# A change to a kernel

A Trainium2 kernel in raw Bass. Each change is traced through the code before it is run; then its result is given, and at the end why.

## The inputs

From the reference program:

~~~python
kernel_name = 'mk_hybrid_d1_jaxref_r8_972ff3'
~~~

The reference program's inputs, by name, type and shape:

~~~text
L0_attn_a_query: float32 [4, 512, 128]
L0_attn_a_W_qkv: float32 [384, 128]
L0_attn_a_b_qkv: float32 [384]
L0_attn_a_W_out: float32 [128, 128]
L0_attn_a_b_out: float32 [128]
L0_attn_a_weight_q: float32 [16, 3, 8]
L0_attn_a_weight_v: float32 [16, 3, 8]
L0_attn_b_Wq: float32 [128, 128]
L0_attn_b_bq: float32 [128]
L0_attn_b_Wk: float32 [128, 128]
L0_attn_b_bk: float32 [128]
L0_attn_b_Wv: float32 [128, 128]
L0_attn_b_bv: float32 [128]
L0_attn_b_Wo: float32 [128, 128]
L0_attn_b_bo: float32 [128]
L0_attn_b_Ws: float32 [16, 128]
L0_attn_b_bs: float32 [16]
L0_ffn_Wg: float32 [128, 8]
L0_ffn_W1: float32 [8, 128, 256]
L0_ffn_W2: float32 [8, 256, 128]
~~~

## The kernel

This version passes the check below. Parts that the changes do not touch are left out, as marked.

~~~python
from contextlib import ExitStack
import concourse.bass as bass
from concourse import mybir
F32 = mybir.dt.float32
F16 = mybir.dt.float16
BF16 = mybir.dt.bfloat16
ALU = mybir.AluOpType
ACT = mybir.ActivationFunctionType
AX_X = mybir.AxisListType.X
P = 128
B, L, D = 4, 512, 128
T = L // P
H, DH = 16, 8
GROUPS, HG = 4, 4
E, HID = 8, 256
HALVES = HID // P
N_GLOBAL = 64
K_TOP = L // 4
# ... lines 19 to 30 left out
UNITS = HG * T + HG + HG // 2
# ... lines 32 to 36 left out
NG = B * GROUPS
class Steps:
    def __init__(self, eng, sem):
        self.eng, self.sem, self.n = eng, sem, 0
    def link(self, ins):
        self.n += 1
        ins.then_inc(self.sem, 1)
        self.eng.wait_ge(self.sem, self.n)
# ... lines 45 to 64 left out
FIRST_ROUNDS = {(2, 4): 1, (2, 5): 1, (2, 6): 2, (3, 0): 2, (3, 1): 2, (3, 2): 2, (3, 3): 2, (3, 4): 1, (3, 5): 2, (3, 6): 1}
FIRST_SCORES = {(3, 4): range(0, 3), (3, 5): range(3, 6), (3, 6): range(6, 9), (3, 7): range(9, 12)}
# ... lines 67 to 72 stand in the diff
    for g in range(NG):
        order += [("qk", g + 2)] * (g + 2 < NG)
# ... lines 75 to 80 stand in the diff
    order += [("norm", NG - 1)] + [("tail", B - 1, k) for k in range(4)]
    uses = {}
    for u in order:
        uses[u] = len(uses)
# ... lines 85 to 90 stand in the diff
    with ctx:
        def sb(name, shape, dt=F32):
            return ctx.enter_context(nc.sbuf_tensor(name, shape, dt))
# ... lines 94 to 97 left out
        HAAR = sb("HAAR", [P, P])
        HINV = sb("HINV", [P, P])
# ... lines 100 to 116 stand in the diff
        IOTA = sb("IOTA", [P, P], BF16)
        TIE = sb("TIE", [P, E, E])
# ... lines 119 to 123 left out
        X = sb("X", [P, B * T, D])
        XNT_ALL = sb("XNT_ALL", [P, B * L])
# ... lines 126 to 132 stand in the diff
        RSTD = {n: sb(f"RSTD_{n}", [P, T]) for n in "agct"}
        XN = {n: sb(f"XN_{n}", [P, T, D]) for n in "agct"}
        XB = [sb(f"XB{n}", [P, T, D]) for n in range(2)]
        HXT = sb("HXT", [P, L])
        QS = sb("QS", [P, L])
        VS = sb("VS", [P, L])
        PR = sb("PR", [P, L])
        CS = sb("CS", [P, L])
        GM = sb("GM", [P, T])
        GL = sb("GL", [P, T, E])
        GE = sb("GE", [P, T, E])
        GP = sb("GP", [P, T, E])
        GT = sb("GT", [P, T, E, E])
        GQ = sb("GQ", [P, T, E, E])
        GR = sb("GR", [P, T, E])
# ... lines 148 to 156 left out
        VGZ = [sb(f"VGZ{n}", [P, H, SLOT]) for n in range(2)]
        OH = [sb(f"OH{n}", [P, HG, T, P], BF16) for n in range(2)]
# ... lines 159 to 167 stand in the diff
        RELU = PT[0:4]
        HID_T = [PT[4:6], PT[6:8]]
# ... lines 170 to 178 stand in the diff
        OUT_BANK = BANK[0]
# ... lines 180 to 185 stand in the diff
            g_mv g_rstd g_xn g_t g_t_s g_logit g_sub g_exp g_comb
            c_mv c_rstd c_xn c_t c_t_s c_qkv c_stored
# ... lines 188 to 197 stand in the diff
        def spread_done(g):
            return 16 * HG * (g // 2 + 1)
        def full(*use):
            return USES[use] + 1
        def free(*use):
            return USES[use]
        def seq(b):
            return slice(b * T, (b + 1) * T)
        def cols(b, t=None):
# ... lines 207 to 212 stand in the diff
            return BANK[6] if w == 0 else BANK[1]
        def sel_columns(w):
# ... lines 215 to 219 left out
        def _(sp):
            sp.dma_start(X[:, seq(0), :], x[:, seq(0), :]).then_inc(S["x0_in"], 16)
            for dst, src in ((HAAR[:, :], haar), (WQV[:, :], w_qv),
                             (CHAN[:, :], chan), (ROW[:, :], rows), (WOUT[:, :], w_out),
                             (HINV[:, :], haar_inv), (IDENT[:, :], ident), (WG[:, :], w_gate),
                             (TIE[:, :, :], tie)):
# ... lines 226 to 236 stand in the diff
                    sp.dma_start(KZ[g % 3][i][r, lo:hi], KALL[g % 2][r, lo:hi]).then_inc(done, 16)
            for g in range(NG):
                sp.wait_ge(S["misc_free"], free("qk", g) + 1)
                sp.wait_ge(S["heads_zero"], 3)
# ... lines 241 to 249 stand in the diff
            steps = Steps(pool, S["pool_step"])
            link = steps.link
            def rstd(n, b):
                pool.wait_ge(S[n + "_mv"], b + 1)
                link(nc.gpsimd.tensor_scalar(VE[n][:, :], MV[n][:, :, 1], LN_EPS, None, ALU.add))
                nc.gpsimd.tensor_tensor(RSTD[n][:, :], VE[n][:, :], HALF[:, :], ALU.pow).then_inc(S[n + "_rstd"], 1)
# ... lines 256 to 274 left out
                nc.gpsimd.tensor_tensor(kst[:, :, :, DH:2 * DH], k, kst[:, :, :, 0:DH], ALU.subtract).then_inc(S["stack"], 1)
            def values(b):
# ... lines 277 to 288 left out
                pair = vgz[:, :, :].rearrange("p (m two) c -> p m two c", two=2)
                link(nc.gpsimd.tensor_copy(pair[0:64, :, 0, 2 * PART:2 * PART + DH], even))
                nc.gpsimd.tensor_copy(pair[64:128, :, 1, 2 * PART:2 * PART + DH], odd).then_inc(S["stack_v"], 1)
                pool.wait_ge(S["stack_v"], b + 1)
            def onehot(g):
                if g >= 2:
                    pool.wait_ge(S["misc_full"], full("kv", g - 2))
# ... lines 296 to 300 left out
            def attended(g):
                pool.wait_ge(S["misc_free"], free("norm", g) + 1)
                link(nc.gpsimd.tensor_tensor(SUM2[:, :, :], NRM[:, :, 0, :], NRM[:, :, 1, :], ALU.add))
                c = g % GROUPS * HG * DH
                o = AT[:, :, c:c + HG * DH].rearrange("p t (i d) -> p t i d", i=HG)
# ... lines 306 to 311 stand in the diff
            pool.wait_ge(S["x0_in"], 16)
# ... lines 313 to 320 left out
            for v32, vgz in zip(V32, VGZ):
                nc.gpsimd.memset(v32[:, :, :, DH:DH + 1], 1.0)
                pair = vgz[:, :, :].rearrange("p (m two) c -> p m two c", two=2)
# ... lines 324 to 351 left out
            for g in range(NG):
# ... lines 353 to 357 left out
                if g == SEL_GROUP:
                    attended(g - 1)
                    pool.wait_ge(S["misc_free"], free("pos") + 1)
# ... lines 361 to 364 left out
                if g % GROUPS == 0 and 2 <= b + 1 < B:
# ... lines 366 to 373 stand in the diff
                if s == 0:
                    act.wait_ge(S["a_haar"], a + 1)
                    nc.scalar.copy(HXT[:, :], A_BANK[0][:, :]).then_inc(S["a_haar_s"], 1)
                elif s == 1:
                    for n, dst in enumerate((QS, VS)):
                        act.wait_ge(S["a_qv"], 2 * a + n + 1)
                        src = A_BANK[1 + n][:, :].rearrange("p (t c) -> p t c", t=T)
# ... lines 381 to 383 left out
                        nc.scalar.copy(dv[:, :, c:P], src[:, :, c:P]).then_inc(S["a_qv_s"], 1)
# ... lines 385 to 393 left out
            def c_step(s, c):
                if s == 2:
                    act.wait_ge(S["c_t"], c + 1)
                    bank = C_BANK if c < B - 1 else BANK[0]
                    nc.scalar.copy(XNT_ALL[:, cols(c)], bank[:, :]).then_inc(S["c_t_s"], 1)
# ... lines 399 to 404 left out
            def tail(b, k):
                if k == 0:
                    act.wait_ge(S["misc_full"], full("tail", b, 0))
                    nc.scalar.activation(ATT[:, :], MISC[:, :], ACT.Copy, scale=1.0 / 3.0).then_inc(S["misc_free"], 1)
# ... lines 409 to 414 stand in the diff
            def ffn(f, beside):
                s = F[f]
                def hidden(n):
                    for hh in range(HALVES):
                        u = n * HALVES + hh
                        act.wait_ge(s["up"], u + 1)
                        if n >= 2:
                            act.wait_ge(s["square_act" if hh else "square"], n - 1)
                        nc.scalar.activation(RELU[u % 4][:, :], UP_BANK[hh][:, :], ACT.Relu).then_inc(s["relu"], 1)
                    if n >= 2:
                        act.wait_ge(s["down"], n - 1)
                    act.wait_ge(s["relu"], u)
                    nc.scalar.activation(HID_T[n % 2][0][:, :], RELU[(u - 1) % 4][:, :], ACT.Square).then_inc(s["square"], 1)
                    act.wait_ge(s["relu"], u + 1)
                    nc.scalar.activation(HID_T[n % 2][1][:, :], RELU[u % 4][:, :], ACT.Square).then_inc(s["square_act"], 1)
                hidden(0)
                for n in range(B * E):
                    if n + 1 < B * E:
                        hidden(n + 1)
                    beside(*divmod(n, E))
            def zero(dst):
# ... lines 436 to 441 stand in the diff
            zero(V32[0][:].rearrange("p t h c -> p (t h c)"))
# ... lines 443 to 452 left out
            def queries_qk(g):
                act.wait_ge(S["misc_full"], full("qk", g))
# ... lines 455 to 487 left out
            def probability(g, u):
# ... lines 489 to 493 left out
                lo, hi = key_range(r) if r < T else (0, T)
# ... lines 495 to 514 left out
            for g in range(NG):
                b = g // GROUPS + 1
                for u in range(UNITS):
# ... lines 518 to 534 left out
                    if u == TAIL_AT + 1:
                        for k in tail_in(g):
                            tail(g // GROUPS - 1, k)
                    if u == AGAIN_AT and g + 1 < NG:
# ... lines 539 to 550 stand in the diff
            link = steps.link
            def stats(n, b):
# ... lines 553 to 557 left out
                last.then_inc(S[n + "_mv"], 1)
            def normalize(n, b, to=None):
# ... lines 560 to 573 stand in the diff
                link(nc.vector.tensor_tensor(GP[:, :, :], GE[:, :, :], GM[:, :].unsqueeze(2).to_broadcast([P, T, E]), ALU.mult))
                mine = GP[:, :, :].unsqueeze(3).to_broadcast([P, T, E, E])
                other = GP[:, :, :].unsqueeze(2).to_broadcast([P, T, E, E])
                nc.vector.tensor_tensor(GT[:, :, :, :], other, mine, ALU.is_gt)
                link(nc.vector.tensor_tensor(GQ[:, :, :, :], other, mine, ALU.is_equal))
                link(nc.vector.tensor_tensor(GQ[:, :, :, :], GQ[:, :, :, :], TIE[:, :, :].unsqueeze(1).to_broadcast([P, T, E, E]), ALU.mult))
                link(nc.vector.tensor_tensor(GT[:, :, :, :], GT[:, :, :, :], GQ[:, :, :, :], ALU.add))
                link(nc.vector.reduce_sum(GR[:, :, :], GT[:, :, :, :], AX_X))
                link(nc.vector.scalar_tensor_tensor(out=GL[:, :, :], in0=GR[:, :, :], scalar=2.0, in1=GP[:, :, :],
                                                    op0=ALU.is_lt, op1=ALU.mult))
# ... lines 584 to 591 stand in the diff
                    q, v, pr = (z[:, :].rearrange("p (t c) -> p t c", t=T) for z in (QS, VS, PR))
# ... lines 593 to 599 left out
                elif s == 3:
                    dve.wait_ge(S["a_back"], a + 1)
                    dve.wait_ge(S["a_xb"], a + 1)
                    nc.vector.tensor_tensor(X[:, seq(a), :], A_BANK[1][:, :].rearrange("p (t d) -> p t d", t=T),
                                            XB[a % 2][:, :, :], ALU.add).then_inc(S["a_x1"], 1)
# ... lines 605 to 613 left out
            def c_step(s, c):
# ... lines 615 to 624 left out
                elif s == 3 + T:
                    dve.wait_ge(S["c_qkv"], (c + 1) * (T + 1))
                    nc.vector.tensor_tensor(VG[64:128, c, :], c_bank(c, T)[64:128, 0:D], ROW[64:128, 3 * D:4 * D],
                                            ALU.add).then_inc(S["c_stored"], 1)
            def tail(b, k):
                if k == 1:
                    dve.wait_ge(S["misc_full"], full("tail", b, 1))
                    dve.wait_ge(S["t_xb"], b + 1)
                    nc.vector.tensor_tensor(X[:, seq(b), :], MISC[:, :].rearrange("p (t d) -> p t d", t=T), XB[b % 2][:, :, :],
                                            ALU.add).then_inc(S["misc_free"], 1)
                    dve.wait_ge(S["misc_free"], free("tail", b, 1) + 1)
                    stats("t", b)
                elif k == 2:
                    normalize("t", b)
# ... lines 639 to 644 stand in the diff
                s = F[f]
                for n in range(B * E):
                    b, e = divmod(n, E)
                    before(b, e)
                    dve.wait_ge(s["down"], n + 1)
                    if e:
                        dve.wait_ge(s["acc"], n)
                    for t in range(T):
                        xt = X[:, b * T + t, :]
                        last = nc.vector.scalar_tensor_tensor(out=xt, in0=DOWN_BANK[n % 2][:, t * P:(t + 1) * P],
                                                              scalar=COMB[:, b * T + t, e:e + 1], in1=xt,
                                                              op0=ALU.mult, op1=ALU.add)
                    last.then_inc(s["acc"], 1)
                    after(b, e)
            taken = [0, 0]
            def rounds(w, halves):
                sc, sw, m8 = SC[0:ROWS_SEL, :], SW[0:ROWS_SEL, :], M8[0:ROWS_SEL, :]
                for n in range(taken[w], taken[w] + halves):
                    if n == 0:
                        dve.wait_ge(S["sel_score_s"], w + 1)
                    src = sc if n < 2 else sw
# ... lines 666 to 686 left out
            def maximum(g, w):
# ... lines 688 to 691 left out
                if t < T:
                    lo, hi = key_range(t)
# ... lines 694 to 742 left out
            def first_after(b, e):
                if b + 2 < B and e == 5:
# ... lines 745 to 750 stand in the diff
                    mask(0)
            ffn(0, first_before, first_after)
            c_step(0, B - 1)
            dve.wait_ge(S["sel_t"], 1)
            marks(BANK[1]).then_inc(S["sel_t_s"], 1)
            maxima(range(12, 14))
            dve.wait_ge(S["sel_pos"], 1)
            places(0, BANK[2]).then_inc(S["sel_done"], 1)
# ... lines 759 to 776 left out
            for g in range(NG):
                b = g // GROUPS - 1
                for u in range(UNITS):
                    maxima(scored_beside(g, u))
                    if (g, u) in MORE_ROUNDS:
# ... lines 782 to 787 stand in the diff
                    if (g, u) == (SEL_GROUP, POS_AT + 1):
                        dve.wait_ge(S["misc_full"], full("pos"))
                        places(1, MISC).then_inc(S["misc_free"], 1)
# ... lines 791 to 798 left out
                    if u == TAIL_AT + 1:
                        for k in tail_in(g):
                            if k != 2:
# ... lines 802 to 818 stand in the diff
            def transposes(dst, src):
                for t in range(T):
                    last = nc.tensor.transpose(dst[:, t * P:(t + 1) * P], src[:, t, :], IDENT[:, :])
                return last
# ... lines 823 to 876 left out
            def tail(b, k):
                pe.wait_ge(S["misc_free"], free("tail", b, k))
                if k == 0:
                    pe.wait_ge(S["att_done"], (b + 1) * GROUPS)
                    last = transposes(MISC, AT)
                elif k == 1:
                    for t in range(T):
# ... lines 884 to 893 stand in the diff
                    last = nc.tensor.transpose(dst[:, t * P:(t + 1) * P], src[:, t, c:c + HG, :].rearrange("p h c -> p (h c)"),
                                               IDH[:, :])
                return last
            def transpose_qk(g):
                pe.wait_ge(S["stack"], g // GROUPS + 1)
                pe.wait_ge(S["misc_free"], free("qk", g))
                transpose_stack(MISC16[:, 0:L], QST[g // GROUPS % 2], g)
                transpose_stack(MISC16[:, L:2 * L], KST[g // GROUPS % 2], g).then_inc(S["misc_full"], 1)
            def ffn(f, beside, next_batch):
                s = F[f]
                def up(n):
                    b, e = divmod(n, E)
                    for hh in range(HALVES):
                        u = n * HALVES + hh
                        if n:
                            pe.wait_ge(s["relu"], u - 1)
                        mm(UP_BANK[hh][:, :], W1[:, e, hh * P:(hh + 1) * P], XNT_ALL[:, cols(b)],
                           start=True, stop=True).then_inc(s["up"], 1)
# ... lines 912 to 954 left out
            def p1(g, w):
# ... lines 956 to 961 left out
                if t < T:
# ... lines 963 to 965 left out
                    lo, hi = key_range(t)
                    last = mm(bank[:, 0:(hi - lo) * P], q[:, t * P:(t + 1) * P], k[:, lo * P:hi * P], start=True, stop=True)
                else:
                    if w == HG * T + HG:
                        pe.wait_ge(TOP_KEYS_IN[g % 2], spread_done(g))
                    first, n = (KS0, K_TOP) if t == T else (KG0, N_GLOBAL)
# ... lines 972 to 974 left out
            def p2(g, r, n):
# ... lines 976 to 979 left out
                if r < T:
                    lo, hi = key_range(r)
                    first = True
                    for side, q in ((0, r - 1), (1, r + 1)):
                        if lo <= q < hi:
                            mm(bank[:, (q - lo) * P:(q - lo + 1) * P], IDB[:, :], BANDK[:, side, :],
                               start=first, stop=False, skip_group_check=True)
                            first = False
# ... lines 988 to 996 left out
            def pv(g, r):
                count = HG // 2 if r == T + 1 else HG
# ... lines 999 to 1098 left out
            for g in range(NG):
                for u in range(UNITS):
# ... lines 1101 to 1112 left out
                    if (g, u) == (SEL_GROUP, SEL_AT):
                        pe.wait_ge(S["sel_mask"], 2)
                        pe.wait_ge(S["misc_free"], free("sel"))
# ... lines 1116 to 1121 stand in the diff
                    if u == KV_AT and g + 2 < NG:
                        gather_kv(g + 2)
                    if u == TAIL_AT:
                        for k in tail_in(g):
                            tail(g // GROUPS - 1, k)
# ... lines 1127 to 1142 stand in the diff
    from concourse.bass_utils import run_bass_kernel_spmd
    a = {n: np.asarray(v) for n, v in inputs.items()}
    A, M, W = "L0_attn_a_", "L0_attn_b_", "L0_ffn_"
# ... lines 1146 to 1158 left out
    row = np.concatenate([a[A + "b_out"], a[M + "bq"], a[M + "bk"], a[M + "bv"], a[M + "bo"]])
# ... lines 1160 to 1162 left out
    for level, first in ((3, 0), (3, 16), (2, 32), (1, 64)):
# ... lines 1164 to 1197 left out
~~~

## The check

Each version is built for the chip and then run in the instruction-level simulator with its race detector on. The run must end, and the outputs must be finite and agree with the reference within bounds. A version can fail by a data race, a semaphore race, a deadlock, NaN or inf, wrong values, a read of memory that it has not written, or a refusal by the build. The simulator fills memory that was never written with NaN and refuses most reads of bytes that still belong to an earlier tile. The race detector takes semaphore waits and drains, with what follows from them, as order. Queue order serves between TensorE's matmuls and transposes, except in the row-tile case below; on another engine it does not order a compute instruction's write after an earlier compute instruction's read, whatever the distance. It also counts as data races, when nothing orders them, two engines on one PSUM bank and 32-partition quadrant, reads included; two matmuls from different row tiles of one tiling mode into one bank and quadrant; and two Pool instructions in which different Q7 cores both read or both write the same 16 partitions, the cores being counted from each operand's start partition. A wait on an engine's compute instruction covers its earlier compute instructions. Most reads of SBUF or PSUM bytes last written under another tensor's name are refused, padding included.

## Change 1, to the kernel above

~~~diff
--- before.py
+++ after.py
@@ -67,6 +67,18 @@
 ZERO_AT = {(0, 3): (1, 0), (0, 4): (1, 1), (0, 7): (1, 2), (1, 0): (1, 3), (1, 3): (2, 0), (1, 4): (2, 1), (1, 7): (2, 2),
            (2, 0): (2, 3), (2, 4): (0, 0), (2, 6): (0, 1), (2, 7): (0, 2), (3, 0): (0, 3)}
 MORE_ROUNDS = {(g, u) for g in range(5) for u in range(1, 22, 3)} - {(4, 13), (4, 16), (4, 19)}
+WAVE = 2
+JT = WAVE * T
+NT = (2 * JT * P + E * (P - 1)) // P
+REGION = JT * P
+SLOTS = E * REGION + P
+ROW_W = D + 2
+UNUSED = 4096
+IN_RING, Y_RING = 8, 4
+DENSE = (B - WAVE) * E
+TWO_TILES = 11
+ROUTE_AT, TABLE_AT = 11, 17
+SUM_AT = {14: 0, 15: 1}
 SEL_GROUP, SEL_AT, POS_AT = 5, 7, 11
 def shared_bank_uses():
     order = [("qk", 0), ("qk", 1), ("kv", 0), ("again", 0), ("kv", 1)]
@@ -75,6 +87,7 @@
         order += [("sel",)] * (g == SEL_GROUP)
         order += [("norm", g - 1)] * (g > 0)
         order += [("pos",)] * (g == SEL_GROUP)
+        order += [("route", routed(g))] * (routed(g) is not None)
         order += [("kv", g + 2)] * (g + 2 < NG)
         order += [("tail", g // GROUPS - 1, k) for k in tail_in(g)]
         order += [("again", g + 1)] * (g + 1 < NG)
@@ -85,6 +98,14 @@
     return uses
 def tail_in(g):
     return (g % GROUPS,) if g >= GROUPS else ()
+def routed(g):
+    return g // GROUPS - 2 if g % GROUPS == 0 and g // GROUPS - 2 in range(WAVE) else None
+def tile_steps(m):
+    first = 2 * min(m, TWO_TILES) + max(m - TWO_TILES, 0)
+    count = 2 if m < TWO_TILES else 1
+    return [i for i in range(first, first + count) if i < NT]
+def slot_count(slot):
+    return len(range(slot, NT, Y_RING))
 def build(nc, x, w_qv, w_out, haar, haar_inv, chan, rows, w_gate, w1, w2, w_qkv, w_s, w_o,
           ident, band_q, band_k, tri, iota, tie, kshift, out):
     ctx = ExitStack()
@@ -100,17 +121,19 @@
         CHAN = sb("CHAN", [P, 10])
         ROW = sb("ROW", [P, 5 * D])
         WG = sb("WG", [P, E])
-        W1 = sb("W1", [P, E, HID])
-        W2 = sb("W2", [P, E, HALVES, D])
+        W12 = sb("W12", [P, E + 1, HID + HALVES * D])
+        W1 = W12[:, 0:E, 0:HID]
+        W2 = W12[:, 0:E, HID:].rearrange("p e (h d) -> p e h d", h=HALVES)
         WQKV = sb("WQKV", [P, 3 * D])
         WS = sb("WS", [P, SLOT])
         WO = sb("WO", [P, D])
         IDENT = sb("IDENT", [P, P])
         BANDQ = sb("BANDQ", [P, 3 * P])
         BANDK = sb("BANDK", [P, 2, P], BF16)
-        BANDK32 = sb("BANDK32", [P, 2 * P])
-        TRI32 = sb("TRI32", [P, 2 * P])
-        IOTA32 = sb("IOTA32", [P, P])
+        POS = sb("POS", [P, T, P])
+        BANDK32, TRI32 = (POS[:, 2 * n:2 * n + 2, :].rearrange("p t s -> p (t s)") for n in range(2))
+        SUM2 = sb("SUM2", [P, T * HG, DH])
+        IOTA32 = SUM2[:, :, :].rearrange("p n d -> p (n d)")
         IDB = sb("IDB", [P, P], BF16)
         IDH = sb("IDH", [P, P], F16)
         TRI = sb("TRI", [P, 2, P], BF16)
@@ -126,7 +149,6 @@
         COMB = sb("COMB", [P, B * T, E])
         QKV = sb("QKV", [P, B * T, 3 * D])
         VG = sb("VG", [P, B, D])
-        POS = sb("POS", [P, T, P])
         STAT = {n: sb(f"STAT_{n}", [P, T, 6]) for n in "agct"}
         MV = {n: sb(f"MV_{n}", [P, T, 2]) for n in "agct"}
         VE = {n: sb(f"VE_{n}", [P, T]) for n in "agct"}
@@ -159,9 +181,9 @@
         QT1 = [sb(f"QT1{n}", [P, L], F16) for n in range(2)]
         QT2 = [sb(f"QT2{n}", [P, L], F16) for n in range(2)]
         KALL = [sb(f"KALL{n}", [P, KW], F16) for n in range(2)]
+        KZ_LATER = [[sb(f"KZ{n}{i}", [P, L]) for i in range(HG)] for n in "BC"]
         KZ = [[r[:, :].bitcast(F16) for r in (QS, VS, PR, HXT)],
-              [sb(f"KZB{i}", [P, L])[:, :].bitcast(F16) for i in range(HG)],
-              [sb(f"KZC{i}", [P, L])[:, :].bitcast(F16) for i in range(HG)]]
+              *([r[:, :].bitcast(F16) for r in later] for later in KZ_LATER)]
         VSEL = [sb(f"VSEL{n}", [P, HG, SLOT]) for n in range(3)]
         JUNK = [XN[n][:, :, :].rearrange("p t d -> p (t d)") for n in "ac"]
         PT = [sb(f"PT{n}", [P, L]) for n in range(PT_RING)]
@@ -170,9 +192,34 @@
         OS = sb("OS", [P, L])
         RD = sb("RD", [P, T * HG, 3])
         NRM = sb("NRM", [P, T * HG, 3, DH])
-        SUM2 = sb("SUM2", [P, T * HG, DH])
         AT = sb("AT", [P, T, D])
         ATT = CS
+        U32 = mybir.dt.uint32
+        MSK = sb("MSK", [P, JT, E], BF16)
+        IDX = sb("IDX", [P, 2, JT], U32)
+        IDY = sb("IDY", [P, Y_RING], U32)
+        PIDX = sb("PIDX", [P, 1])
+        EBASE = sb("EBASE", [P, E])
+        K128 = sb("K128", [P, JT])
+        TILEI = sb("TILEI", [P, NT])
+        TABLE = sb("TABLE", [P, NT], mybir.dt.int32)
+        small = XN["g"][:, :, :].rearrange("p t d -> p (t d)")
+        GW, GK, GS = (small[:, n * T * E:(n + 1) * T * E].rearrange("p (t e) -> p t e", t=T) for n in range(3))
+        NTE, FIRST, LAST, COUNT = (small[:, P + n * E:P + (n + 1) * E] for n in range(4))
+        TE, TS = (small[:, 2 * P + n * NT:2 * P + (n + 1) * NT] for n in range(2))
+        QKV_A, QKV_B = (QKV[:, n * JT:(n + 1) * JT, :].rearrange("p n c -> p (n c)") for n in range(2))
+        XROW = QKV_A[:, 0:2 * JT * ROW_W].rearrange("p (k j c) -> p k j c", k=2, j=JT)
+        QKV_A = QKV_A[:, 2 * JT * ROW_W:]
+        YST = [QKV_A[:, n * D:(n + 1) * D] for n in range(Y_RING)]
+        XTS = [QKV_A[:, (Y_RING + n) * P:(Y_RING + n + 1) * P] for n in range(2)]
+        XT_IN = [QKV_B[:, n * ROW_W:(n + 1) * ROW_W] for n in range(IN_RING)]
+        QKV_B = QKV_B[:, IN_RING * ROW_W:]
+        TR = [QKV_B[:, n * HID:(n + 1) * HID] for n in range(2)]
+        TH = [QKV_B[:, (2 + n) * HID:(3 + n) * HID] for n in range(2)]
+        WST = [*KZ_LATER[0], *KZ_LATER[1]]
+        YB = [[r[:, :].rearrange("p (t d) -> p t d", t=T) for r in pair] for pair in ((QS, VS), (PR, HXT))]
+        XS = nc.dram_tensor("xs", [SLOTS, ROW_W], F32)
+        YT = nc.dram_tensor("yt", [2 * JT * P, D], F32)
         BANK = [ctx.enter_context(nc.psum_tensor(f"BANK{n}", [P, 512], F32)) for n in range(8)]
         UP_BANK, DOWN_BANK = BANK[0:2], BANK[2:4]
         A_BANK, C_BANK = BANK[4:7], BANK[7]
@@ -180,6 +227,7 @@
         P2_BANK = BANK[1:4]
         P1_BANK = BANK[4:7]
         MISC = BANK[7]
+        T_BANK, U_BANK, D_BANK = BANK[4], BANK[5:7], BANK[3]
         MISC16 = MISC[:, :].bitcast(F16)
         names = """x0_in x_in first_in rest_in bias_ready consts_ready
             a_mv a_rstd a_xn a_haar a_haar_s a_qv a_qv_s a_prod a_coef a_coef_s a_back a_xb a_x1
@@ -188,10 +236,16 @@
             sel_score sel_score_s sel_mask sel_t sel_t_s sel_pos sel_done
             zero_ready act_zero1 act_zero2 heads_zero keys_in0 keys_in1 top_keys_in0 top_keys_in1 stack stack_hi value_hi stack_v onehot onehot_dve p1_done max_done
             misc_full misc_free p2_done exp_done pv_done out_s att_done
+            g_twice r_mask r_idx r_table zeroed scattered
+            tile_in0 tile_in1 tile_in2 tile_in3 tile_in4 tile_in5 tile_in6 tile_in7 tile_t tile_xt tile_up tile_relu tile_sq tile_down tile_y
+            y_out0 y_out1 y_out2 y_out3 y_in0 y_in1 x_sum
             t_xb t_mv t_rstd t_xn t_exp t_comb stored dve_step pool_step""".split()
         S = {n: sem(n) for n in names}
         F = [{n: sem(f"ffn{f}_{n}") for n in ("up", "relu", "square", "square_act", "down", "acc")}
              for f in range(2)]
+        TILE_IN = [S[f"tile_in{n}"] for n in range(IN_RING)]
+        Y_OUT = [S[f"y_out{n}"] for n in range(Y_RING)]
+        Y_IN = [S["y_in0"], S["y_in1"]]
         KEYS_IN = [S["keys_in0"], S["keys_in1"]]
         TOP_KEYS_IN = [S["top_keys_in0"], S["top_keys_in1"]]
         USES = shared_bank_uses()
@@ -207,6 +261,8 @@
             return slice(b * L, (b + 1) * L) if t is None else slice(b * L + t * P, b * L + (t + 1) * P)
         def c_bank(c, t):
             return C_BANK if c < B - 1 else BANK[3 if t % 2 == 0 else 0]
+        def t_norm(b, t):
+            return XROW[:, 0, b * T + t, 0:D] if b < WAVE else XN["t"][:, t, :]
         def c_norm(c):
             return XN["c"] if c < B - 1 else XN["t"]
         def score_bank(w):
@@ -226,11 +282,15 @@
                 sp.dma_start(dst, src).then_inc(S["first_in"], 16)
             for b in range(1, B):
                 sp.dma_start(X[:, seq(b), :], x[:, seq(b), :]).then_inc(S["x_in"], 16)
-            for dst, src in ((W1[:, :, :], w1), (W2[:, :, :, :], w2), (WQKV[:, :], w_qkv),
+            for dst, src in ((W1, w1), (W2, w2), (WQKV[:, :], w_qkv),
                              (BANDK32[:, :], band_k), (TRI32[:, :], tri), (IOTA32[:, :], iota),
                              (WS[:, :], w_s), (WO[:, :], w_o), (BANDQ[:, :], band_q),
                              (KSH[:, :], kshift)):
                 sp.dma_start(dst, src).then_inc(S["rest_in"], 16)
+            sp.wait_ge(S["act_zero1"], 1)
+            per, reps = SLOTS * ROW_W // P, 25
+            sp.dma_start(XS[:, :].rearrange("r c -> (r c)").rearrange("(p k n) -> p k n", p=P, k=reps),
+                         W12[:, E, 0:per // reps].unsqueeze(1).to_broadcast([P, reps, per // reps])).then_inc(S["zeroed"], 16)
             def spread(g, lo, hi, done):
                 for i in range(HG):
                     r = slice(32 * i, 32 * i + 32)
@@ -241,9 +301,38 @@
                 spread(g, 0, KS0, KEYS_IN[g % 2])
                 sp.wait_ge(S["misc_free"], free("kv", g) + 1)
                 spread(g, KS0, KW, TOP_KEYS_IN[g % 2])
-            for b in range(B):
-                sp.wait_ge(F[1]["acc"], b * E + E)
+            sp.wait_ge(S["r_table"], 1)
+            sp.wait_ge(S["scattered"], 16 * 2 * JT)
+            sp.wait_ge(S["stack"], B)
+            sp.wait_ge(S["stack_v"], B)
+            sp.wait_ge(S["p2_done"], (NG - 2) * UNITS)
+            for n in range(NT):
+                slot = n % IN_RING
+                row = sp.value_load(TABLE[0:1, n:n + 1], min_val=0, max_val=E * JT)
+                if n == HG:
+                    sp.wait_ge(S["p2_done"], (NG - 1) * UNITS)
+                if n >= IN_RING:
+                    sp.wait_ge(S["tile_y"], n - IN_RING + 1)
+                sp.dma_start(XT_IN[slot], XS[:, :].rearrange("(r p) c -> p r c", p=P)[:, bass.DynSlice(row, 1), :]
+                             .rearrange("p r c -> p (r c)")).then_inc(TILE_IN[slot], 16)
+                sp.dma_start(WST[slot][:, :], W12[:, bass.DynSlice(row // JT, 1), :].rearrange("p e c -> p (e c)")
+                             ).then_inc(TILE_IN[slot], 16)
+            def store(b):
                 sp.dma_start(out[:, seq(b), :], X[:, seq(b), :]).then_inc(S["stored"], 16)
+            sp.wait_ge(F[1]["acc"], E)
+            store(WAVE)
+            sp.wait_ge(S["p2_done"], NG * UNITS)
+            for slot in range(Y_RING):
+                sp.wait_ge(Y_OUT[slot], 16 * slot_count(slot))
+            for b in range(WAVE):
+                for k in range(2):
+                    first = k * JT * P + b * L
+                    sp.dma_start(YB[b][k], YT[first:first + L, :].rearrange("(t p) d -> p t d", p=P)).then_inc(Y_IN[b], 16)
+            for b in range(WAVE):
+                sp.wait_ge(S["x_sum"], b + 1)
+                store(b)
+            sp.wait_ge(F[1]["acc"], DENSE)
+            store(B - 1)
             sp.wait_ge(S["stored"], 16 * B)
         @block.gpsimd
         def _(pool):
@@ -306,6 +395,21 @@
                 two = SUM2[:, :, :].rearrange("p (t i) d -> p t i d", t=T)
                 third = NRM[:, :, 2, :].rearrange("p (t i) d -> p t i d", t=T)
                 nc.gpsimd.tensor_tensor(o, two, third, ALU.add).then_inc(S["att_done"], 1)
+            def scatter(b, n):
+                j, k = b * T + n // 2, n % 2
+                if n == 0:
+                    pool.wait_ge(S["zeroed"], 16)
+                    pool.wait_ge(S["r_idx"], b + 1)
+                    pool.wait_ge(S["g_twice"], b + 1)
+                nc.gpsimd.indirect_dma_start(
+                    XS[:, :], bass.IndirectOffsetOnAxis(ap=IDX[:, k, j:j + 1], axis=0), XROW[:, k, j, :], None,
+                    bounds_check=SLOTS - 1, oob_is_err=False).then_inc(S["scattered"], 16)
+            def tile_out(n):
+                slot = n % Y_RING
+                pool.wait_ge(S["tile_y"], n + 1)
+                nc.gpsimd.indirect_dma_start(
+                    YT[:, :], bass.IndirectOffsetOnAxis(ap=IDY[:, slot:slot + 1], axis=0), YST[slot], None,
+                    bounds_check=2 * JT * P - 1, oob_is_err=False).then_inc(Y_OUT[slot], 16)
             nc.gpsimd.memset(ZERO[:, :], 0.0).then_inc(S["zero_ready"], 1)
             link(nc.gpsimd.memset(HALF[:, :], -0.5))
             rstd("a", 0)
@@ -366,8 +470,16 @@
                     stacks(b + 1)
                 if g % GROUPS == 1 and 2 <= b + 1 < B:
                     values(b + 1)
+                for a in range(WAVE):
+                    lo = T * (g - GROUPS * a - 2 * GROUPS - 2 + a)
+                    if 0 <= lo < 2 * T:
+                        for n in range(lo, lo + T):
+                            scatter(a, n)
             attended(NG - 1)
-            rstd("t", B - 1)
+            for n in range(NT):
+                tile_out(n)
+                if n == 5:
+                    rstd("t", B - 1)
         @block.scalar
         def _(act):
             def a_step(s, a):
@@ -409,6 +521,9 @@
                 elif k == 2:
                     act.wait_ge(S["misc_full"], full("tail", b, 2))
                     nc.scalar.copy(XNT_ALL[:, cols(b)], MISC[:, :]).then_inc(S["misc_free"], 1)
+                    if b < WAVE:
+                        j = slice(b * T, (b + 1) * T)
+                        nc.scalar.copy(XROW[:, 1, j, 0:D], XROW[:, 0, j, 0:D]).then_inc(S["g_twice"], 1)
             def t_exp(b):
                 act.wait_ge(S["misc_free"], free("tail", b, 3) + 1)
                 nc.scalar.activation(GE[:, :, :], GL[:, :, :], ACT.Exp).then_inc(S["t_exp"], 1)
@@ -436,6 +551,7 @@
                 n = dst.shape[1]
                 return nc.scalar.copy(dst, ZERO[:, 0:1].to_broadcast([P, n]))
             act.wait_ge(S["zero_ready"], 1)
+            zero(W12[:, E, :])
             for st in (*QST, *KST):
                 last = zero(st[:].rearrange("p t h c -> p (t h c)").bitcast(F32))
             last.then_inc(S["act_zero1"], 1)
@@ -539,12 +655,48 @@
                         transposed_again(g + 1)
             outputs(NG - 1)
             t_exp(B - 2)
-            def last_beside(b, e):
-                if b == 0 and e in (1, 4):
-                    tail(B - 1, 0 if e == 1 else 2)
-                if b == 0 and e == 5:
+            def tile_copy(n):
+                act.wait_ge(S["tile_t"], n + 1)
+                nc.scalar.copy(XTS[n % 2], T_BANK[:, 0:P]).then_inc(S["tile_xt"], 1)
+            def tile_hidden(n):
+                act.wait_ge(S["tile_up"], n + 1)
+                nc.scalar.activation(TR[n % 2], U_BANK[n % 2][:, 0:HID], ACT.Relu).then_inc(S["tile_relu"], 1)
+                if n >= 2:
+                    act.wait_ge(S["tile_down"], n - 1)
+                act.wait_ge(S["tile_relu"], n + 1)
+                nc.scalar.activation(TH[n % 2], TR[n % 2], ACT.Square).then_inc(S["tile_sq"], 1)
+            def tile_step(i):
+                if i + 1 < NT:
+                    tile_copy(i + 1)
+                tile_hidden(i)
+            s = F[1]
+            def hidden(n):
+                for hh in range(HALVES):
+                    u = n * HALVES + hh
+                    act.wait_ge(s["up"], u + 1)
+                    if n >= 2:
+                        act.wait_ge(s["square_act" if hh else "square"], n - 1)
+                    nc.scalar.activation(RELU[u % 4][:, :], UP_BANK[hh][:, :], ACT.Relu).then_inc(s["relu"], 1)
+                if n >= 2:
+                    act.wait_ge(s["down"], n - 1)
+                act.wait_ge(s["relu"], u)
+                nc.scalar.activation(HID_T[n % 2][0][:, :], RELU[(u - 1) % 4][:, :], ACT.Square).then_inc(s["square"], 1)
+                act.wait_ge(s["relu"], u + 1)
+                nc.scalar.activation(HID_T[n % 2][1][:, :], RELU[u % 4][:, :], ACT.Square).then_inc(s["square_act"], 1)
+            tile_copy(0)
+            hidden(0)
+            for m in range(DENSE):
+                steps = tile_steps(m)
+                for i in steps[0:1]:
+                    tile_step(i)
+                if m + 1 < DENSE:
+                    hidden(m + 1)
+                if m in (1, 4):
+                    tail(B - 1, 0 if m == 1 else 2)
+                for i in steps[1:]:
+                    tile_step(i)
+                if m == 5:
                     t_exp(B - 1)
-            ffn(1, last_beside)
         @block.vector
         def _(dve):
             steps = Steps(dve, S["dve_step"])
@@ -560,14 +712,15 @@
                 dve.wait_ge(S[n + "_rstd"], b + 1)
                 to = to or XN[n]
                 for t in range(T):
-                    last = nc.vector.tensor_scalar(to[:, t, :], X[:, b * T + t, :], MV[n][:, t, 0:1],
+                    dst = t_norm(b, t) if n == "t" else to[:, t, :]
+                    last = nc.vector.tensor_scalar(dst, X[:, b * T + t, :], MV[n][:, t, 0:1],
                                                    RSTD[n][:, t:t + 1], ALU.subtract, ALU.mult)
                 last.then_inc(S[n + "_xn"], 1)
             def gate_differences(logits, done):
                 link(nc.vector.reduce_max(GM[:, :], logits, AX_X))
                 nc.vector.tensor_tensor(GL[:, :, :], logits, GM[:, :].unsqueeze(2).to_broadcast([P, T, E]),
                                         ALU.subtract).then_inc(done, 1)
-            def gate(n, b):
+            def ranks(n, b):
                 dve.wait_ge(S[n + "_exp"], b + 1)
                 link(nc.vector.reduce_sum(GM[:, :], GE[:, :, :], AX_X))
                 link(nc.vector.reciprocal(GM[:, :], GM[:, :]))
@@ -584,8 +737,79 @@
                 link(nc.vector.reduce_sum(GM[:, :], GL[:, :, :], AX_X))
                 link(nc.vector.tensor_scalar(GM[:, :], GM[:, :], 1e-8, None, ALU.add))
                 link(nc.vector.reciprocal(GM[:, :], GM[:, :]))
-                nc.vector.tensor_tensor(COMB[:, seq(b), :], GL[:, :, :], GM[:, :].unsqueeze(2).to_broadcast([P, T, E]),
-                                        ALU.mult).then_inc(S[n + "_comb"], 1)
+            def weights(dst):
+                return nc.vector.tensor_tensor(dst, GL[:, :, :], GM[:, :].unsqueeze(2).to_broadcast([P, T, E]), ALU.mult)
+            def gate(n, b):
+                ranks(n, b)
+                weights(COMB[:, seq(b), :]).then_inc(S[n + "_comb"], 1)
+            def choices(b):
+                j = slice(b * T, (b + 1) * T)
+                ranks("t", b)
+                nc.vector.tensor_scalar(MSK[:, j, :], GR[:, :, :], 2.0, None, ALU.is_lt).then_inc(S["r_mask"], 1)
+                link(weights(GW))
+                for k in range(2):
+                    link(nc.vector.scalar_tensor_tensor(out=GK, in0=GR[:, :, :], scalar=float(k), in1=GW,
+                                                        op0=ALU.is_equal, op1=ALU.mult))
+                    link(nc.vector.reduce_sum(XROW[:, k, j, D], GK, AX_X))
+            def slots(b):
+                j = slice(b * T, (b + 1) * T)
+                dve.wait_ge(S["misc_full"], full("route", b))
+                if b == WAVE - 1:
+                    link(nc.vector.tensor_copy(COUNT, MISC[:, T * E:T * E + E]))
+                nc.vector.tensor_tensor(GS, MISC[:, 0:T * E].rearrange("p (t e) -> p t e", t=T),
+                                        EBASE[:, :].unsqueeze(1).to_broadcast([P, T, E]), ALU.add).then_inc(S["misc_free"], 1)
+                dve.wait_ge(S["misc_free"], free("route", b) + 1)
+                for k in range(2):
+                    link(nc.vector.scalar_tensor_tensor(out=GK, in0=GR[:, :, :], scalar=float(k), in1=GS,
+                                                        op0=ALU.is_equal, op1=ALU.mult))
+                    with nc.allow_low_precision(reason="row numbers, whole and below 2 ** 24"):
+                        last = nc.vector.reduce_sum(IDX[:, k, j], GK, AX_X)
+                    if k == 0:
+                        link(last)
+                last.then_inc(S["r_idx"], 1)
+            def table():
+                many = GT[:, :, :, :].rearrange("p t e f -> p (t e f)")[:, 0:E * JT].rearrange("p (e k) -> p e k", e=E)
+                begun = GQ[:, :, :, :].rearrange("p t e f -> p (t e f)")[:, 0:NT * E].rearrange("p (n e) -> p n e", e=E)
+                link(nc.vector.tensor_tensor(many, COUNT.unsqueeze(2).to_broadcast([P, E, JT]),
+                                             K128[:, :].unsqueeze(1).to_broadcast([P, E, JT]), ALU.is_gt))
+                link(nc.vector.reduce_sum(NTE, many, AX_X))
+                link(nc.vector.tensor_tensor(many, TIE[:, :, :], NTE.unsqueeze(1).to_broadcast([P, E, E]), ALU.mult))
+                link(nc.vector.reduce_sum(FIRST, many, AX_X))
+                link(nc.vector.tensor_tensor(LAST, FIRST, NTE, ALU.add))
+                link(nc.vector.tensor_tensor(begun, TILEI[:, :].unsqueeze(2).to_broadcast([P, NT, E]),
+                                             LAST.unsqueeze(1).to_broadcast([P, NT, E]), ALU.is_ge))
+                link(nc.vector.reduce_sum(TE, begun, AX_X))
+                link(nc.vector.tensor_tensor(begun, begun, NTE.unsqueeze(1).to_broadcast([P, NT, E]), ALU.mult))
+                link(nc.vector.reduce_sum(TS, begun, AX_X))
+                link(nc.vector.tensor_tensor(TS, TILEI[:, :], TS, ALU.subtract))
+                link(nc.vector.scalar_tensor_tensor(out=TS, in0=TE, scalar=float(JT), in1=TS, op0=ALU.mult, op1=ALU.add))
+                nc.vector.tensor_scalar(TABLE[:, :], TS, float(E * JT), None, ALU.min).then_inc(S["r_table"], 1)
+            def routing_constants():
+                dve.wait_ge(S["rest_in"], 160)
+                scratch = GT[:, :, :, :].rearrange("p t e f -> p (t e f)")[:, 0:P]
+                nc.vector.tensor_scalar(EBASE[:, :], IOTA32[:, 0:E], float(REGION), -float(REGION + 1), ALU.mult, ALU.add)
+                nc.vector.tensor_scalar(K128[:, :], IOTA32[:, 0:JT], float(P), -float(P), ALU.mult, ALU.add)
+                nc.vector.tensor_scalar(TILEI[:, :], IOTA32[:, 0:NT], -1.0, None, ALU.add)
+                link(nc.vector.tensor_tensor(scratch, IDENT[:, :], IOTA32[:, :], ALU.mult))
+                link(nc.vector.reduce_sum(PIDX[:, :], scratch, AX_X))
+                link(nc.vector.tensor_scalar(PIDX[:, :], PIDX[:, :], -float(P + 1 + UNUSED), None, ALU.add))
+            def row_numbers():
+                dve.wait_ge(S["stack"], WAVE)
+                dve.wait_ge(S["stack_v"], WAVE)
+                link(nc.vector.tensor_scalar(XROW[:, :, :, D + 1], IOTA[:, 0:2 * JT].rearrange("p (k j) -> p k j", k=2),
+                                             float(P), PIDX[:, 0:1], ALU.mult, ALU.add))
+            def tile_y(n):
+                slot, row = n % Y_RING, XT_IN[n % IN_RING]
+                dve.wait_ge(S["tile_down"], n + 1)
+                if n >= Y_RING:
+                    dve.wait_ge(Y_OUT[slot], 16 * (n // Y_RING))
+                nc.vector.tensor_scalar(IDY[:, slot:slot + 1], row[:, D + 1:D + 2], float(UNUSED), None, ALU.add)
+                nc.vector.tensor_scalar(YST[slot], D_BANK[:, 0:D], row[:, D:D + 1], None, ALU.mult).then_inc(S["tile_y"], 1)
+            def add_experts(b):
+                dve.wait_ge(Y_IN[b], 32)
+                x = X[:, seq(b), :]
+                link(nc.vector.tensor_tensor(x, x, YB[b][0], ALU.add))
+                nc.vector.tensor_tensor(x, x, YB[b][1], ALU.add).then_inc(S["x_sum"], 1)
             def a_step(s, a):
                 if s == 1:
                     dve.wait_ge(S["a_qv_s"], 2 * a + 2)
@@ -639,6 +863,8 @@
                 elif k == 3:
                     dve.wait_ge(S["misc_full"], full("tail", b, 3))
                     gate_differences(MISC[:, 0:T * E].rearrange("p (t e) -> p t e", t=T), S["misc_free"])
+                elif k == 4 and b < WAVE:
+                    choices(b)
                 elif k == 4:
                     gate("t", b)
             def ffn(f, before, after):
@@ -745,6 +971,8 @@
                     stats("a", b + 2)
                 if b + 2 < B and e == 6:
                     normalize("a", b + 2)
+                if (b, e) == (0, 5):
+                    routing_constants()
                 rounds(0, 2 * FIRST_ROUNDS.get((b, e), 0))
                 maxima(FIRST_SCORES.get((b, e), ()))
                 if (b, e) == (B - 1, E - 2):
@@ -782,6 +1010,12 @@
                         rounds(1, 1)
                         if taken[1] == 2 * ROUNDS:
                             mask(1)
+                    if (g, u) == (SEL_GROUP, 2):
+                        row_numbers()
+                    if routed(g) is not None and u == ROUTE_AT + 1:
+                        slots(routed(g))
+                    if routed(g) == WAVE - 1 and u == TABLE_AT:
+                        table()
                     if (g, u) == (SEL_GROUP, SEL_AT + 1):
                         dve.wait_ge(S["misc_full"], full("sel"))
                         marks(MISC).then_inc(S["misc_free"], 1)
@@ -802,17 +1036,31 @@
                                 tail(b, k)
             tail(B - 2, 4)
             divide(NG - 1)
-            def last_before(b, e):
-                if b == 0 and e == 0:
-                    dve.wait_ge(S["t_comb"], B - 1)
-                if b == B - 1 and e == 0:
-                    dve.wait_ge(S["t_comb"], B)
-            def last_after(b, e):
-                if b == 0:
-                    k = {2: 1, 3: 2, 5: 3, 6: 4}.get(e)
-                    if k:
-                        tail(B - 1, k)
-            ffn(1, last_before, last_after)
+            s = F[1]
+            dve.wait_ge(S["t_comb"], 1)
+            for m in range(DENSE):
+                b, e = WAVE + m // E, m % E
+                steps = tile_steps(m)
+                for i in steps[0:1]:
+                    tile_y(i)
+                if m == E:
+                    dve.wait_ge(S["t_comb"], 2)
+                dve.wait_ge(s["down"], m + 1)
+                if e:
+                    dve.wait_ge(s["acc"], m)
+                for t in range(T):
+                    xt = X[:, b * T + t, :]
+                    last = nc.vector.scalar_tensor_tensor(out=xt, in0=DOWN_BANK[0][:, t * P:(t + 1) * P],
+                                                          scalar=COMB[:, b * T + t, e:e + 1], in1=xt,
+                                                          op0=ALU.mult, op1=ALU.add)
+                last.then_inc(s["acc"], 1)
+                for i in steps[1:]:
+                    tile_y(i)
+                k = {2: 1, 3: 2, 5: 3, 6: 4}.get(m)
+                if k:
+                    tail(B - 1, k)
+                if m in SUM_AT:
+                    add_experts(SUM_AT[m])
         @block.tensor
         def _(pe):
             mm = nc.tensor.matmul
@@ -884,10 +1132,50 @@
                         last = mm(MISC[:, t * P:(t + 1) * P], ATT[:, t * P:(t + 1) * P], WO[:, :], start=True, stop=True)
                 elif k == 2:
                     pe.wait_ge(S["t_xn"], b + 1)
-                    last = transposes(MISC, XN["t"])
+                    for t in range(T):
+                        last = nc.tensor.transpose(MISC[:, t * P:(t + 1) * P], t_norm(b, t), IDENT[:, :])
                 else:
                     last = gating(MISC, b)
                 last.then_inc(S["misc_full"], 1)
+            def route(b):
+                j0 = b * T
+                pe.wait_ge(S["r_mask"], b + 1)
+                pe.wait_ge(S["misc_free"], free("route", b))
+                for t in range(T):
+                    for j in range(j0 + t, -1, -1):
+                        last = mm(MISC[:, t * E:(t + 1) * E], TRI[:, 0 if j == j0 + t else 1, :], MSK[:, j, :],
+                                  start=(j == j0 + t), stop=(j == 0))
+                if b == WAVE - 1:
+                    for j in range(JT):
+                        last = mm(MISC[:, T * E:T * E + E], TRI[:, 1, :], MSK[:, j, :], start=(j == 0), stop=(j == JT - 1))
+                last.then_inc(S["misc_full"], 1)
+            def tile_turn(n):
+                pe.wait_ge(TILE_IN[n % IN_RING], 32 * (n // IN_RING + 1))
+                if n:
+                    pe.wait_ge(S["tile_xt"], n)
+                nc.tensor.transpose(T_BANK[:, 0:P], XT_IN[n % IN_RING][:, 0:D], IDENT[:, :]).then_inc(S["tile_t"], 1)
+            def tile_up(n):
+                pe.wait_ge(S["tile_xt"], n + 1)
+                if n >= 2:
+                    pe.wait_ge(S["tile_relu"], n - 1)
+                for hh in range(HALVES):
+                    last = mm(U_BANK[n % 2][:, hh * P:(hh + 1) * P], WST[n % IN_RING][:, hh * P:(hh + 1) * P], XTS[n % 2],
+                              start=True, stop=True)
+                last.then_inc(S["tile_up"], 1)
+            def tile_down(n):
+                pe.wait_ge(S["tile_sq"], n + 1)
+                if n:
+                    pe.wait_ge(S["tile_y"], n)
+                for hh in range(HALVES):
+                    last = mm(D_BANK[:, 0:D], TH[n % 2][:, hh * P:(hh + 1) * P],
+                              WST[n % IN_RING][:, HID + hh * D:HID + (hh + 1) * D], start=(hh == 0), stop=(hh == HALVES - 1))
+                last.then_inc(S["tile_down"], 1)
+            def tile_step(i):
+                if i + 1 < NT:
+                    tile_up(i + 1)
+                if i + 2 < NT:
+                    tile_turn(i + 2)
+                tile_down(i)
             def transpose_stack(dst, src, g):
                 c = g % GROUPS * HG
                 for t in range(T):
@@ -1116,6 +1404,8 @@
                         sel_marks(MISC).then_inc(S["misc_full"], 1)
                     if u == NORM_AT and g:
                         norm(g - 1)
+                    if routed(g) is not None and u == ROUTE_AT:
+                        route(routed(g))
                     if (g, u) == (SEL_GROUP, POS_AT):
                         pe.wait_ge(S["misc_free"], free("pos"))
                         sel_places(MISC).then_inc(S["misc_full"], 1)
@@ -1127,16 +1417,42 @@
                     if u == AGAIN_AT and g + 1 < NG:
                         transpose_again(g + 1)
             pv(NG - 1, T + 1)
+            tile_turn(0)
+            tile_up(0)
             norm(NG - 1)
-            def last_beside(b, e):
-                if b == 0:
-                    k = {1: 0, 2: 1, 4: 2, 5: 3}.get(e)
-                    if k is not None:
-                        tail(B - 1, k)
-            def tail_done(b):
-                if b == B - 1:
+            s = F[1]
+            def up(m):
+                b, e = WAVE + m // E, m % E
+                for hh in range(HALVES):
+                    u = m * HALVES + hh
+                    if m:
+                        pe.wait_ge(s["relu"], u - 1)
+                    mm(UP_BANK[hh][:, :], W1[:, e, hh * P:(hh + 1) * P], XNT_ALL[:, cols(b)],
+                       start=True, stop=True).then_inc(s["up"], 1)
+            up(0)
+            tile_turn(1)
+            for m in range(DENSE):
+                e = m % E
+                steps = tile_steps(m)
+                if m + 1 == E:
                     pe.wait_ge(S["misc_free"], free("tail", B - 1, 3) + 1)
-            ffn(1, last_beside, tail_done)
+                if m + 1 < DENSE:
+                    up(m + 1)
+                for i in steps[0:1]:
+                    tile_step(i)
+                pe.wait_ge(s["square"], m + 1)
+                pe.wait_ge(s["square_act"], m + 1)
+                pe.wait_ge(s["acc"], m)
+                for t in range(T):
+                    for hh in range(HALVES):
+                        last = mm(DOWN_BANK[0][:, t * P:(t + 1) * P], HID_T[m % 2][hh][:, t * P:(t + 1) * P],
+                                  W2[:, e, hh, :], start=(hh == 0), stop=(hh == HALVES - 1))
+                last.then_inc(s["down"], 1)
+                k = {1: 0, 2: 1, 4: 2, 5: 3}.get(m)
+                if k is not None:
+                    tail(B - 1, k)
+                for i in steps[1:]:
+                    tile_step(i)
 def kernel(**inputs):
     import numpy as np
     import concourse.bacc as bacc
~~~

### Trace

1. Diff in order.
 - Constants: JT=8, NT=(2048+1016)//128=23, REGION=1024, SLOTS=8320, ROW_W=130, DENSE=16. MISC gains a "route" use at g=8 and g=12.
 - Buffers: W1 and W2 become views of W12 with a ninth row. BANDK32 and TRI32 lie in POS, IOTA32 in SUM2, the route scratch in XN["g"], the tile buffers in QKV, WST in KZB/KZC, YB in QS/VS/PR/HXT. XS and YT are in DRAM.
 - Banks: T=4, U=5,6, D=3; the dense FFN keeps 0, 1 and 2.
 - SP: zero fill, tile loads, reordered stores. Pool: scatters and tile outputs. ACT, DVE and PE: the second FFN becomes 16 dense steps (batches 2 and 3) plus 23 routed tiles (batches 0 and 1).

2. Sizes. QKV halves hold 3072 floats. Half A: XROW 2·8·130=2080, leaving 992 for YST 512 plus XTS 256. Half B: XT_IN 8·130=1040, leaving 2032 for TR 512 plus TH 512. In `small`, GW/GK/GS end at 96, the counts at 160, TS at 256+46=302, all under 512. WST is 512 wide, as is a W12 row (256+256). SBUF gains a 2 KiB row and small tiles and sheds 2.5 KiB of constants, so growth is negligible.

3. Zero fill. `per` = 8320·130/128 = 8450 and /25 = 338 ≤ 512. `zero(W12[:, E, :])` precedes the instruction carrying `act_zero1`, and SP waits for that. A repeating source is allowed. Every load DMA was issued before this wait, so no load is stuck behind it.

4. Aliased constants. Is IOTA32 read after SUM2 is overwritten? `routing_constants` runs on DVE in ffn(0) at (0,5) after `rest_in` 160 (ten loads of 16). SUM2 is written by `attended`, which waits for `misc_free` of "norm"; that follows DVE's later `divide`. Closed for DVE. The conversions of BANDK32 and TRI32 are in left-out lines.

5. Slot arithmetic. K128=iota·128−128 and TILEI=iota−1 both take iota to begin at 1. EBASE is then 1024e−1, which fits an inclusive prefix count. In `route`, group t starts with j=j0+t and adds the all-ones matrix for earlier j. Each `start` clears the bank's bits but not data, as the Trainium skill's PSUM page states, and earlier groups are already complete, so they keep their sums.
 Table: NTE=ceil(count/128); TIE·NTE sums lower experts; TE counts finished experts; TS=n−FIRST; the row is 8·TE+TS, clamped to 64. Row 64 gives XS rows 8192..8319, all zero, and W12 row 8, zero. Total tiles never exceed 23.

6. Row numbers. PIDX=p+1−(129+4096)=p−4224; adding 128·(kj+1) gives 128·kj+p−4096. IDY adds 4096, giving 0..2047; an empty slot gives 4096, above 2047, and is skipped by `oob_is_err=False`. YB reads k·1024+b·512+128t+p, the same order. All 2048 YT rows are thus written once before the read.

7. QKV lifetime. XROW covers batches 0 and 1. `row_numbers` waits `stack` 2 and `stack_v` 2 at g=5; the normalized rows come at g=6 on the same DVE after a linked wait. XT_IN waits for both counts at 4. TR, TH and XTS are written only after PE has seen TILE_IN, which follows those SP waits. Other readers of QKV, if any, are not printed.

8. Scatter. For a=0, lo=4(g−10): g=10 and 11; for a=1, 4(g−13): g=13 and 14. `slots(0)` is at g=8, `slots(1)` at g=12. Pool waits `zeroed`, `r_idx` and `g_twice`; `r_idx` covers the weights and row numbers earlier on DVE, `g_twice` the ACT copy. Each row is unique, so the scatter writes are disjoint. SP waits 16·16=256, the full total. The DMA page of the Trainium skill warns about intermediate counts on a shared semaphore; only the full total is used here.

9. KZ reuse. KZB's last group is 13 and KZC's is 14. WST[0..3] wait `p2_done` 14·22; n==4 waits 15·22; YB waits 16·22 for group 15's KZ[0]. Matches.

10. Tile ring. Tile 8 waits `tile_y` 1: PE has finished with slot 0 and DVE has read its row, both before that increment. PE waits 32·(n//8+1), both DMAs. Tile 22 is slot 6 and waits `tile_y` 15, PE waits 96. Y slots: tile 4 waits Y_OUT[0] 16; final counts are 6, 6, 6, 5.

11. Does ACT overwrite TR while its own older Square reads it? Queue order alone would not count. tile_hidden(n) waits tile_up n+1; PE issues up(n) after down(n−2), which waited `tile_sq` n−1. So the Square of n−2 is ordered. TH waits `tile_down` n−1. XTS: turn(n) follows up(n−1) on PE, so `tile_t` n+1 covers up(n−2).

12. Banks. D_BANK down(n) waits `tile_y` n. U_BANK up(n) waits `tile_relu` n−1. T_BANK turn(n) waits `tile_xt` n. DOWN_BANK[0] waits `acc` m. At the start, banks 3–6 held scores; the last `pv` depends on their exponentials and maxima. Bank 0 comes after norm's use of the outputs.

13. Deadlock at the start. PE: turn(0), up(0) needs `tile_xt` 1; ACT gives it after outputs(15) and t_exp(2), neither needing norm(15). PE then norm, up(0), turn(1). ACT m=0: copy(1), tile_hidden(0), hidden(1), copy(2), tile_hidden(1). PE m=0: up(1) after two relus, tile up(1), turn(2), down(0), dense down, then up(2), turn(3), down(1), which waits `tile_y` 1 from DVE's first tile. Progress.

14. Middle. DVE ends m=2 with tiles 0..5 done and stats of batch 3; Pool's `rstd` follows tile_out(5), needing `tile_y` 6. DVE tile_y(6), (7) need outputs 2 and 3. So t_rstd arrives at m=3, PE's transpose at m=4, gating at m=5, gate at m=6. PE's wait at m=7 then holds. ACT tail at m=1 sits before tile_step(3), PE's likewise.

15. End. Tile 22 is at m=11. SP stores batch 2 after `acc` 8, awaits Y_OUT, loads YB; DVE waits Y_IN 32 after m=14 and 15. No cycle. `t_comb` counts 1 and 2 match batches 2 and 3, as `choices` skips it.

16. MISC order. Route is after norm and before kv; PE tests follow that sequence. One `misc_full` and one `misc_free` per use. The position of tail(b,4), which makes `r_mask`, is left out; were it after u=12 at g=8, DVE would block itself. No printed line shows that.

17. Build rules. IDX from a reduction is inside `allow_low_precision`; MSK and TABLE are not reductions; DMA offsets in DRAM and SBUF step whole blocks with partitions in dim 0. Pool touches no PSUM.

18. Nothing printed fails. The riskiest access is the overlay of WST on KZB/KZC, closed by `sp.wait_ge(S["p2_done"], (NG - 1) * UNITS)` and its predecessor. What remains is unseen placement and treatment of dynamic DMA; the forecast is a pass.

Verdict before the run: it passes the check (chance of passing: 75 in 100).

### Result

The version passed the check.

## Why change 1 passed

A near version deadlocked:

~~~text
DeadlockException: Deadlock detected!
simulate(): machine quiescent with 8 timeline(s) still parked — deadlock:
  Core 0: DVE waits for PE, PE waits for ACT, ACT waits for DVE.
  Core 0: DVE is stuck at I-5675 (EventSemaphore, just before kernel.py:806): tile_down (Sem184) is 11 and must be >= 12. PE I-10691 (Matmult, kernel.py:1170) would add 1, but comes 7 instructions after I-10682, where PE is stuck; 11 more instructions would add to it.
[cut]
~~~

From that version to this one:

~~~diff
--- before.py
+++ after.py
@@ -694,8 +694,8 @@
                 if m in (1, 4):
                     tail(B - 1, 0 if m == 1 else 2)
+                for i in steps[1:]:
+                    tile_step(i)
                 if m == 5:
                     t_exp(B - 1)
-                for i in steps[1:]:
-                    tile_step(i)
         @block.vector
         def _(dve):
~~~

The easiest place to break is ACT at m = 5. `tile_steps(5)` is [10, 11], and DVE runs `tile_y(11)` before its `tail(B - 1, 3)`, which supplies the `misc_free` increment that ACT's `t_exp(B - 1)` waits for. `tile_y(11)` needs `tile_down` 12. PE's `tile_down(11)` needs `tile_sq` 12, and in the same step `tile_up(12)` first needs `tile_xt` 13. Both come from ACT's `tile_step(11)`.

In the passing version `for i in steps[1:]: tile_step(i)` stands before `if m == 5: t_exp(B - 1)`, so ACT delivers both before it waits for DVE. In the near version `t_exp` came first: ACT waited for DVE, DVE for PE, PE for ACT. The message gives that ring, with `tile_down` "is 11 and must be >= 12", which is tile 11. PE's exact wait is not named in the printed part; likely it is `tile_xt` 13 in `tile_up(12)`. The rule comes from the code: each engine meets its waits in program order, and these three orders close a ring. The message confirms it.

The trace in hindsight. The forecast was right. Steps 13 to 15 tested for deadlock, and step 14 came closest: it placed "gating at m=5, gate at m=6" and ACT's tail at m = 1, but it did not place `t_exp(B - 1)` against `tile_step(11)`. That order is the one that decides the near version, so the main risk was left unproved. Step 18 named the WST overlay as riskiest; the near run exposes the ACT order instead, and the overlay's waits do hold. Steps 4, 7 and 16 rested partly on left-out lines: the constant conversions, other readers of QKV, and the place of `tail(b, 4)`. The pass settles these for the simulator, along with step 18's doubt about dynamic DMA; it settles nothing about the chip.

To carry over. When two work streams are interleaved by hand on several engines, list each engine's waits and increments in order for every iteration that also carries a side task, and check that no engine waits for a side result before issuing work that the side result's producer needs first.
